# A change to a kernel

A Trainium2 kernel in Tile. Each change is traced through the code before it is run; then its result is given, and at the end why.

## The inputs

The reference program's inputs, by name, type and shape:

~~~text
x: float32 [4, 1024, 256]
ctx_1024: float32 [4, 77, 256]
mask_BxS2_ik1: int32 [4, 77]
g_xattn: float32 [2]
g_ffn: float32 [2]
L0_ffn_gate_w: float32 [8, 256]
L0_ffn_gate_b: float32 [8]
L0_ffn_w1: float32 [8, 256, 256]
L0_ffn_b1: float32 [8, 256]
L0_ffn_w3: float32 [8, 256, 256]
L0_ffn_b3: float32 [8, 256]
L0_ffn_w2: float32 [8, 256, 256]
L0_ffn_b2: float32 [8, 256]
L0_ffn_ws1: float32 [512, 256]
L0_ffn_bs1: float32 [512]
L0_ffn_ws3: float32 [512, 256]
L0_ffn_bs3: float32 [512]
L0_ffn_ws2: float32 [256, 512]
L0_ffn_bs2: float32 [256]
L1_xattn_Wq: float32 [256, 16]
L1_xattn_bq: float32 [16]
L1_xattn_Wk: float32 [256, 16]
L1_xattn_bk: float32 [16]
L1_xattn_Wv: float32 [256, 16]
L1_xattn_bv: float32 [16]
L1_xattn_Wo: float32 [256, 256]
L1_xattn_bo: float32 [256]
L1_ffn_w_gate: int32 [768, 256]
L1_ffn_w_up: int32 [768, 256]
L1_ffn_w_down: int32 [256, 768]
~~~

## The kernel

This version passes the check below. Parts that the changes do not touch are left out, as marked.

~~~python
from collections import deque
from contextlib import ExitStack, nullcontext
import concourse.bass as bass
import concourse.tile as tile
from concourse import mybir
from concourse._compat import with_exitstack
from concourse.masks import make_identity
F32 = mybir.dt.float32
F32R = mybir.dt.float32r
I32 = mybir.dt.int32
U32 = mybir.dt.uint32
AF = mybir.ActivationFunctionType
ALU = mybir.AluOpType
AX = mybir.AxisListType
PSUM = bass.MemoryType.PSUM
P = 128
B, S, D = 4, 1024, 256
SK = 77
DC = D // P
NT = S // P
BLK = 512
TB = BLK // P
NB = S // BLK
E = 8
SH = 2
EI = 256
IC = EI // P
FG = 3
DH = 16
HEADS = D // DH
TS = 256
TT = TS // P
NTILES = (2 * B * S + E * (TS - 1)) // TS
CAPR = B * S + TS
W = D + 2 * E
FAR = 16384.0
ROWS = E * CAPR + E * TS
NEG = -1.0e10
BIG = 3.0e38
UPPER_HALF = 0xFFFFF000
@with_exitstack
def kernel_body(
    ctx: ExitStack,
    tc: tile.TileContext,
    x: bass.AP,
    context: bass.AP,
    mask: bass.AP,
    g_xattn: bass.AP,
# ... lines 49 to 75 left out
):
    nc = tc.nc
    const = ctx.enter_context(tc.tile_pool(name="const", bufs=1))
    xp = ctx.enter_context(tc.tile_pool(name="x", bufs=1))
    wp = ctx.enter_context(tc.tile_pool(name="weights", bufs=1))
    big = ctx.enter_context(tc.tile_pool(name="big", bufs=6))
    xnp = ctx.enter_context(tc.tile_pool(name="xn", bufs=3))
    work = ctx.enter_context(tc.tile_pool(name="work", bufs=7))
    small = ctx.enter_context(tc.tile_pool(name="small", bufs=2))
    ps_up = ctx.enter_context(tc.tile_pool(name="ps_up", bufs=4, space=PSUM))
    ps_dn = ctx.enter_context(tc.tile_pool(name="ps_dn", bufs=2, space=PSUM))
    ps_tp = ctx.enter_context(tc.tile_pool(name="ps_tp", bufs=2, space=PSUM))
    ident = const.tile([P, P], F32, name="ident")
    make_identity(nc, ident)
    xs = [xp.tile([P, NT, D], F32, tag=f"x{b}", name=f"x{b}") for b in range(B)]
    x_v = x.rearrange("b (p t) d -> b p t d", p=P)
    out_v = out.rearrange("b (p t) d -> b p t d", p=P)
    cv = const.tile([SK, B, D], F32, name="cv")
    mask_i = const.tile([SK, B], I32, name="mask_i")
    tg_in = const.tile([P, 4], F32, name="tg_in")
    gw = const.tile([P, DC, E], F32, name="gw")
    gb = const.tile([E, 1], F32, name="gb")
    nc.sync.dma_start(xs[0][:, : NT // 2], x_v[0][:, : NT // 2])
    nc.scalar.dma_start(cv, context.rearrange("b k d -> k b d"))
    nc.sync.dma_start(xs[0][:, NT // 2 :], x_v[0][:, NT // 2 :])
    nc.scalar.dma_start(mask_i, mask.rearrange("b k -> k b"))
    nc.scalar.dma_start(tg_in[:, 0:2], g_xattn.partition_broadcast(P))
# ... lines 103 to 105 left out
    for b in range(1, B):
        nc.sync.dma_start(xs[b], x_v[b])
    b13 = const.tile([P, 2, E, IC], F32, name="b13")
    bs13 = const.tile([P, 2, SH, IC], F32, name="bs13")
    for i, (r, sh) in enumerate(((b1, bs1), (b3, bs3))):
        nc.scalar.dma_start(bs13[:, i], sh)
        nc.scalar.dma_start(b13[:, i], r)
    b2_sb = const.tile([E + 1, D], F32, name="b2_sb")
    nc.scalar.dma_start(b2_sb[:E], b2)
    nc.scalar.dma_start(b2_sb[E : E + 1], bs2)
    ws1_sb, ws3_sb, ws2_sb = [], [], []
    for g in range(SH):
        for sb, src, n in zip((ws1_sb, ws3_sb, ws2_sb), (ws1, ws3, ws2), ("ws1", "ws3", "ws2")):
            t = wp.tile([P, 2, EI], F32, tag=f"{n}_{g}", name=f"{n}_{g}")
            nc.sync.dma_start(t, src[:, g])
            sb.append(t)
    wq_sb = const.tile([P, DC, DH], F32, name="wq_sb")
    wk_sb = const.tile([P, DC, DH], F32, name="wk_sb")
    wv_sb = const.tile([P, DC, DH], F32, name="wv_sb")
    bqkv = const.tile([DH, 3], F32, name="bqkv")
    for i, (t, w, bias) in enumerate(((wq_sb, wq, bq), (wk_sb, wk, bk), (wv_sb, wv, bv))):
        nc.sync.dma_start(t, w)
        nc.sync.dma_start(bqkv[:, i : i + 1], bias)
    wo_sb = work.tile([P, DC, D], F32, tag="t2k", name="wo_sb")
    nc.sync.dma_start(wo_sb, wo)
    bo_sb = const.tile([1, D], F32, name="bo_sb")
    nc.sync.dma_start(bo_sb, bo)
    mhalf = const.tile([P, TB], F32, name="mhalf")
    nc.vector.memset(mhalf, -0.5)
    order = const.tile([P, 1, E], F32, name="order")
    for e in range(E):
        nc.vector.memset(order[:, :, e : e + 1], float(E - e))
    upper = const.tile([P, P], F32, name="upper")
    nc.gpsimd.memset(upper, 1.0)
    nc.gpsimd.affine_select(
        out=upper, in_=upper, pattern=[[1, P]], compare_op=ALU.is_gt, fill=0.0, base=0,
        channel_multiplier=-1,
    )
    ones_sq = const.tile([P, P], F32, name="ones_sq")
    nc.vector.memset(ones_sq, 1.0)
    carry = const.tile([P, 1, E], F32, name="carry0")
    for e in range(E):
        nc.vector.memset(carry[:, :, e : e + 1], float(e * (CAPR // P)))
    steps = const.tile([P, 1, B * S // TS], F32, name="steps")
    nc.gpsimd.iota(
        steps, pattern=[[0, 1], [TS, B * S // TS]], base=0, channel_multiplier=0,
        allow_small_or_imprecise_dtypes=True,
    )
    numbers = const.tile([P, NTILES, 1], F32, name="numbers")
    nc.gpsimd.iota(
        numbers, pattern=[[1, NTILES], [0, 1]], base=0, channel_multiplier=0,
        allow_small_or_imprecise_dtypes=True,
    )
    zero_row = const.tile([P, 1, W], F32, name="zero_row")
    nc.vector.memset(zero_row, 0.0)
    zero = zero_row.to_broadcast([P, TT, W])
    token = const.tile([P, B, NT, 1], F32, name="token")
    nc.gpsimd.iota(
        token, pattern=[[S, B], [1, NT], [0, 1]], base=-int(FAR), channel_multiplier=NT,
        allow_small_or_imprecise_dtypes=True,
# ... lines 166 to 168 left out
    def disjoint(key, ins):
        tc.declare_no_dep(ins.ins, group=key, reason="rows of their own")
        tc.add_to_no_dep_group(key, ins.ins)
    def zero_rest():
        for i in range(E):
            rows = slice(E * CAPR + i * TS, E * CAPR + (i + 1) * TS)
            disjoint("xg", nc.sync.dma_start(
                xg[rows].rearrange("(p tt) d -> p tt d", tt=TT), zero
            ))
    tg = const.tile([P, 4], F32, name="tg")
    nc.scalar.activation(tg, tg_in, AF.Tanh)
    tg_x0, tg_x1, tg_f0, tg_f1 = (tg[:, i : i + 1] for i in range(4))
    m01 = const.tile([SK, B], F32, name="m01")
    nc.vector.tensor_scalar(m01, mask_i, 0.0, None, ALU.not_equal)
    neg = const.tile([SK, B], F32, name="neg")
    nc.vector.tensor_scalar(neg, m01, 1.0, -NEG, ALU.subtract, ALU.mult)
    cT = const.tile([P, DC, B * SK], F32, name="cT")
    def context_T():
        for dc in range(DC):
            pt = ps_tp.tile([P, BLK], F32, tag="tp", name=f"pt_c{dc}")
            for b in range(B):
                nc.tensor.transpose(
                    pt[:, b * SK : (b + 1) * SK],
                    cv[:, b, dc * P : (dc + 1) * P],
                    ident[:SK, :SK],
                )
            nc.vector.tensor_copy(cT[:, dc], pt[:, : B * SK])
    dense, aside = deque(), deque()
    spare = [0.0]
    def fill(us):
        spare[0] += us
        while dense and spare[0] >= dense[0][0] / 2:
            cost, work_item = dense.popleft()
            spare[0] -= cost
            work_item()
        if not dense:
            spare[0] = 0.0
    def slot(us, n=2):
        fill(us)
        for _ in range(min(n, len(aside))):
            aside.popleft()()
    def drain():
        while dense:
            dense.popleft()[1]()
        spare[0] = 0.0
    rows, later = {}, {}
    def stats(b, blk, name):
        mv = small.tile([P, TB, 2], F32, tag="mv", name=f"mv_{name}{b}_{blk}", bufs=6)
        for tt in range(TB):
            st = small.tile([P, 6], F32, tag="st", name=f"st_{name}{b}_{blk}_{tt}", bufs=4)
            nc.vector.bn_stats(st, xs[b][:, blk * TB + tt])
            nc.vector.bn_aggr(mv[:, tt], st)
        ve = small.tile([P, TB], F32, tag="ve", name=f"ve_{name}{b}_{blk}")
        nc.gpsimd.tensor_scalar(ve, mv[:, :, 1], 1e-5, None, ALU.add)
        rs = small.tile([P, TB], F32, tag="rs", name=f"rs_{name}{b}_{blk}", bufs=6)
        nc.gpsimd.tensor_tensor(rs, ve, mhalf, ALU.pow)
        nb = small.tile([P, TB], F32, tag="nb", name=f"nb_{name}{b}_{blk}", bufs=6)
        nc.gpsimd.tensor_tensor(nb, mv[:, :, 0], rs, ALU.mult)
        nc.gpsimd.tensor_scalar(nb, nb, -1.0, None, ALU.mult)
        return rs, nb
    def normalized(b, blk, name, rs, nb):
        if name == "b" and blk == 0:
            rows[b] = xnp.tile([P, NT, W], F32, tag="rows", name=f"rows{b}", bufs=2)
        if name in "cd" and blk == 0:
            later[name, b] = xnp.tile([P, NT, W], F32, tag="rows", name=f"xn_{name}{b}", bufs=2)
        xns = []
        for tt in range(TB):
            if name == "b":
                xn = rows[b][:, blk * TB + tt, :D]
            elif name in "cd":
                xn = later[name, b][:, blk * TB + tt, :D]
            else:
                xn = xnp.tile([P, D], F32, tag="xn", name=f"xn_{name}{b}_{blk}_{tt}", bufs=6)
            nc.scalar.activation(
                xn, xs[b][:, blk * TB + tt], AF.Identity,
                bias=nb[:, tt : tt + 1], scale=rs[:, tt : tt + 1],
            )
            xns.append(xn)
        return xns
    def turned(xns, name):
        pts = [ps_tp.tile([P, BLK], F32, tag="tp", name=f"pt_{name}_{dc}") for dc in range(DC)]
        for tt in range(TB):
            for dc in range(DC):
                nc.tensor.transpose(
                    pts[dc][:, tt * P : (tt + 1) * P], xns[tt][:, dc * P : (dc + 1) * P], ident
                )
        return pts
    def transposed(b, name):
        t = big.tile([P, NB, DC, BLK], F32, tag="big", name=f"xnT_{name}{b}")
        return [t[:, blk] for blk in range(NB)]
    blocks = [(b, blk) for b in range(B) for blk in range(NB)]
    xnTs, xns_a, xns_b, xns_c, xns_d = {}, {}, {}, {}, {}
    xnT_a, score, prob, probT, ln = {}, {}, {}, {}, {}
    xns = {"a": xns_a, "b": xns_b, "c": xns_c, "d": xns_d}
    def ln1(name, n):
        ln[name, n] = stats(*blocks[n], name)
    def ln2(name, n):
        xns[name][n] = normalized(*blocks[n], name, *ln.pop((name, n)))
    def a2(n):
        b, blk = blocks[n]
        if blk == 0:
            xnT_a[b] = transposed(b, "a")
        pts = turned(xns_a.pop(n), f"a{n}")
        nc.scalar.copy(xnT_a[b][blk][:, 0], pts[0])
        nc.vector.tensor_copy(xnT_a[b][blk][:, 1], pts[1])
    def a3(n):
        b, blk = blocks[n]
        scT = ps_up.tile([P, BLK], F32, tag="up", name=f"scT{n}")
        for dc in range(DC):
            nc.tensor.matmul(
                scT[:SK],
                lhsT=cT[:, dc, b * SK : (b + 1) * SK],
                rhs=xnT_a[b][blk][:, dc],
                start=(dc == 0),
                stop=(dc == DC - 1),
            )
        score[n] = work.tile([SK, BLK], F32, tag="t2k", name=f"scs{n}")
        nc.scalar.activation(
            score[n], scT[:SK], AF.Identity, bias=neg[:, b : b + 1], scale=m01[:, b : b + 1]
        )
    def a4(n):
        scs = score.pop(n)
        sc = ps_tp.tile([P, BLK], F32, tag="tp", name=f"sc{n}")
        for tt in range(TB):
            nc.tensor.transpose(
                sc[:, tt * SK : (tt + 1) * SK], scs[:, tt * P : (tt + 1) * P], ident[:SK, :SK]
            )
        nmx = small.tile([P, TB], F32, tag="nmx", name=f"nmx{n}")
        nc.vector.tensor_reduce(
            nmx,
            sc[:, : TB * SK].rearrange("p (t k) -> p t k", k=SK),
            AX.X,
            ALU.max,
            negate=True,
        )
        pr = work.tile([P, TB, SK], F32, tag="pr", name=f"pr{n}", bufs=2)
        sm = small.tile([P, TB], F32, tag="sm", name=f"sm{n}", bufs=4)
        for tt in range(TB):
            nc.scalar.activation(
                pr[:, tt],
                sc[:, tt * SK : (tt + 1) * SK],
                AF.Exp,
                bias=nmx[:, tt : tt + 1],
                accum_out=sm[:, tt : tt + 1],
            )
        prob[n] = pr, sm
    def a5(n):
        pr, sm = prob.pop(n)
        pt = ps_tp.tile([P, BLK], F32, tag="tp", name=f"pt_p{n}")
        for tt in range(TB):
            nc.tensor.transpose(pt[:SK, tt * P : (tt + 1) * P], pr[:, tt], ident)
        prT = work.tile([SK, BLK], F32, tag="gT", name=f"prT{n}", bufs=3)
        nc.vector.tensor_copy(prT, pt[:SK])
        probT[n] = prT, sm
    def a6(n):
        b, blk = blocks[n]
        prT, sm = probT.pop(n)
        rr = small.tile([P, TB], F32, tag="rr", name=f"rr{n}", bufs=2)
        nc.vector.reciprocal(rr, sm)
        nc.vector.tensor_scalar(rr, rr, tg_x0, None, ALU.mult)
        for t in range(blk * TB, (blk + 1) * TB, 2):
            o = ps_dn.tile([P, 2, D], F32, tag="dn", name=f"pv{n}_{t}")
            for j in range(2):
                tt = t + j - blk * TB
                nc.tensor.matmul(
                    o[:, j], lhsT=prT[:, tt * P : (tt + 1) * P], rhs=cv[:, b],
                    start=True, stop=True,
                )
            for j in range(2):
                tt = t + j - blk * TB
                nc.vector.scalar_tensor_tensor(
                    xs[b][:, t + j], o[:, j], rr[:, tt : tt + 1], xs[b][:, t + j],
                    ALU.mult, ALU.add,
                )
    gates = []
    logits = {}
    def b2_(n):
        b, blk = blocks[n]
        if blk == 0:
            xnTs[b] = transposed(b, "b")
        pts = turned(xns_b[n], f"b{n}")
        nc.scalar.copy(xnTs[b][blk][:, 0], pts[0])
        nc.vector.tensor_copy(xnTs[b][blk][:, 1], pts[1])
    def b3_(n):
        b, blk = blocks[n]
        plT = ps_up.tile([P, BLK], F32, tag="up", name=f"plT{n}")
        for dc in range(DC):
            nc.tensor.matmul(
                plT[:E], lhsT=gw[:, dc], rhs=xnTs[b][blk][:, dc],
                start=(dc == 0), stop=(dc == DC - 1),
            )
        lgT = work.tile([E, BLK], F32, tag="gT", name=f"lgT{n}", bufs=3)
        nc.scalar.activation(lgT, plT[:E], AF.Identity, bias=gb)
        logits[n] = lgT
    def b4_(n):
        b, blk = blocks[n]
        lgT = logits.pop(n)
        pl = ps_dn.tile([P, TB, E], F32, tag="dn", name=f"pl{n}")
        for tt in range(TB):
            nc.tensor.transpose(pl[:, tt], lgT[:, tt * P : (tt + 1) * P], ident[:E, :E])
        if blk == 0:
            logits[b, "lg"] = small.tile([P, NT, E], F32, tag="r_lg", name=f"r_lg{b}")
        nc.vector.tensor_copy(logits[b, "lg"][:, blk * TB : (blk + 1) * TB], pl)
    ranked, weighed = {}, {}
    def routing(b):
        nonlocal carry
        def new(n, shape=(P, NT, E)):
            return small.tile(list(shape), F32, tag=f"r_{n}", name=f"r_{n}{b}", bufs=1)
        def wide(a):
            return a.to_broadcast([P, NT, E])
        lg = logits.pop((b, "lg"))
        hot = small.tile([P, 2, NT, E], F32, tag="hot", name=f"hot{b}")
# ... lines 381 to 406 left out
        carry = const.tile([P, 1, E], F32, name=f"carry{b + 1}")
# ... lines 408 to 412 left out
    def weights(b):
        acc, s2, hot = ranked[b]
        ex = weighed.pop(b)
        def wide(a):
            return a.to_broadcast([P, NT, E])
        def new(n, shape=(P, NT, E)):
            return small.tile(list(shape), F32, tag=f"r_{n}", name=f"r_{n}{b}", bufs=1)
# ... lines 420 to 424 left out
        g = const.tile([P, NT, E + 1], F32, name=f"gate{b}")
# ... lines 426 to 432 left out
    def ranks(b):
        acc, s2, hot = ranked.pop(b)
        rank = ps_dn.tile([P, D], F32, tag="dn", name=f"rank{b}")
        flat = "p t e -> p (t e)"
        nc.tensor.matmul(
            rank[:, : NT * E], lhsT=upper, rhs=acc[:, 4:].rearrange(flat), start=True, stop=False
        )
        nc.tensor.matmul(
            rank[:, : NT * E], lhsT=ones_sq, rhs=s2.rearrange(flat), start=False, stop=True
        )
        at = small.tile([P, 2, NT, E], F32, tag="r_at", name=f"r_at{b}", bufs=1)
        for k in range(2):
            nc.vector.tensor_mul(
                at[:, k], hot[:, k], rank[:, : NT * E].rearrange("p (t e) -> p t e", e=E)
            )
        place_f = small.tile([P, 2, NT, 1], F32, tag="place_f", name=f"place_f{b}")
        nc.vector.tensor_reduce(place_f, at, AX.X, ALU.add)
        place = small.tile([P, 2, NT, 1], I32, tag="place", name=f"place{b}")
        nc.vector.tensor_copy(place, place_f)
        def scatter(t, k):
            disjoint("xg", nc.gpsimd.indirect_dma_start(
                out=xg,
                out_offset=bass.IndirectOffsetOnAxis(ap=place[:, k, t], axis=0),
                in_=rows[b][:, t],
                in_offset=None,
            ))
        for t in range(NT):
            for k in range(2):
                aside.append(lambda t=t, k=k: scatter(t, k))
    tiles = {}
    def tile_table():
        pc = ps_dn.tile([P, D], F32, tag="dn", name="ends")
        nc.tensor.matmul(pc[:, :E], lhsT=ones_sq, rhs=carry[:, 0], start=True, stop=True)
        ends_i = const.tile([P, E], I32, name="ends_i")
        nc.vector.tensor_copy(ends_i, pc[:, :E])
        cnt = const.tile([P, E, 1], F32, name="cnt")
# ... lines 469 to 472 left out
        more = small.tile([P, E, B * S // TS], F32, tag="tbl", name="more", bufs=2)
# ... lines 474 to 476 left out
        need = const.tile([P, E, 1], F32, name="need")
        nc.vector.tensor_reduce(need, more, AX.X, ALU.add)
        end = const.tile([P, 1, E], F32, name="end")
# ... lines 480 to 484 left out
        past = small.tile([P, NTILES, E], F32, tag="tbl", name="past", bufs=2)
# ... lines 486 to 488 left out
        ej = const.tile([P, NTILES, 1], F32, name="ej")
        nc.vector.tensor_reduce(ej, past, AX.X, ALU.add)
        of = small.tile([P, NTILES, E], F32, tag="tbl", name="of", bufs=2)
        nc.vector.tensor_mul(of, past, need.rearrange("p e o -> p o e").to_broadcast(wide))
        tb = const.tile([P, NTILES, 1], F32, name="tb")
        nc.vector.tensor_reduce(tb, of, AX.X, ALU.add)
        row = const.tile([P, NTILES, 1], F32, name="row")
# ... lines 496 to 498 left out
        table = const.tile([P, NTILES, 2], I32, name="table")
        nc.vector.tensor_copy(table[:, :, 0:1], row)
        nc.vector.tensor_scalar(table[:, :, 1:2], ej, float(E - 1), None, ALU.min)
        tiles.update(table=table)
# ... lines 503 to 510 left out
        own4 = const.tile([P, NTILES, 1, E], F32, name="own")
        own = own4[:, :, 0]
        last = const.tile([P, 1, E], F32, name="last")
        nc.vector.tensor_scalar(last, order, -1.0, float(E), ALU.mult, ALU.add)
        nc.vector.tensor_tensor(own, last.to_broadcast(wide), ej.to_broadcast(wide), ALU.is_equal)
        bt = const.tile([P, 2, IC, NTILES, 1], F32, name="bt")
        for i in range(2):
            for ic in range(IC):
                of = small.tile([P, NTILES, E], F32, tag="tbl", name=f"of{i}_{ic}", bufs=2)
# ... lines 520 to 524 left out
        tiles.update(bt=bt, own=own4)
    begun = []
    def tile_load(j):
        with tc.issue_after(begun[-2].ins) if len(begun) > 1 else nullcontext():
            return tile_load_now(j)
    def tile_load_now(j):
        table = tiles["table"]
        row = nc.sync.value_load(table[0:1, j, 0:1], min_val=0, max_val=ROWS - TS)
        t = big.tile([P, TT * W + 6 * EI], F32, tag="big", name=f"rows_and_weights{j}")
        xr = t[:, : TT * W].rearrange("p (tt d) -> p tt d", tt=TT)
        w = t[:, TT * W :].rearrange("p (i c n) -> p i c n", i=3, n=EI)
        nc.sync.dma_start(xr, xg[bass.ds(row, TS)].rearrange("(p tt) d -> p tt d", tt=TT))
        e = nc.sync.value_load(table[0:1, j, 1:2], min_val=0, max_val=E - 1)
        for i, src in enumerate((w1, w3, w2)):
            ins = nc.sync.dma_start(w[:, i : i + 1], src[:, bass.ds(e, 1)])
        begun.append(ins)
        return xr, [w[:, i] for i in range(3)]
    def tile_places(j, xr):
        each = small.tile([P, TT, 2, E], F32, tag="each", name=f"each{j}", bufs=3)
        nc.vector.tensor_mul(
            each,
            xr[:, :, D:].rearrange("p tt (w e) -> p tt w e", w=2),
            tiles["own"][:, j : j + 1].to_broadcast([P, TT, 2, E]),
        )
        at = small.tile([P, TT, 2], F32, tag="rowat", name=f"rowat{j}", bufs=4)
        nc.vector.tensor_reduce(at, each, AX.X, ALU.add)
        place = small.tile([P, TT], I32, tag="rowplace", name=f"rowplace{j}", bufs=4)
        nc.vector.tensor_scalar(place, at[:, :, 1], FAR, None, ALU.add)
        return at, place
    def tile_transposed(j, xr):
        pt = ps_tp.tile([P, DC, TS], F32, tag="tp", name=f"pt_r{j}")
        for dc in range(DC):
            for tt in range(TT):
                nc.tensor.transpose(
                    pt[:, dc, tt * P : (tt + 1) * P], xr[:, tt, dc * P : (dc + 1) * P], ident
                )
        xrT = work.tile([P, DC, TS], F32, tag="t2k", name=f"xrT{j}")
        nc.vector.tensor_copy(xrT, pt)
        return xrT
    def tile_up(j, xrT, w):
        bt = tiles["bt"]
        ps = []
        for n, wa in (("pa", w[0]), ("pc", w[1])):
            o = ps_up.tile([P, IC, TS], F32, tag="up", name=f"{n}_r{j}")
# ... lines 569 to 578 left out
        hr = work.tile([P, IC, TS], F32, tag="t2k", name=f"hr{j}")
        for ic in range(IC):
            s = work.tile([P, TS], F32, tag="sr", bufs=3, name=f"sr{j}_{ic}")
# ... lines 582 to 586 left out
    def tile_down(j, hr, w, at, place):
        o = ps_dn.tile([P, TT, D], F32, tag="dn", name=f"y_r{j}")
        for tt in range(TT):
# ... lines 590 to 597 left out
        y = work.tile([P, TT, D], F32, tag="t2k", name=f"yr{j}")
        for tt in range(TT):
            nc.scalar.activation(y[:, tt], o[:, tt], AF.Identity, scale=at[:, tt, 0:1])
        for tt in range(TT):
            disjoint("yg", nc.gpsimd.indirect_dma_start(
                out=yg,
                out_offset=bass.IndirectOffsetOnAxis(ap=place[:, tt : tt + 1], axis=0),
                in_=y[:, tt],
                in_offset=None,
                bounds_check=2 * B * S - 1,
                oob_is_err=False,
            ))
    def routed():
        ahead = 4
        loaded = [tile_load(j) for j in range(ahead)]
        xrT = tile_transposed(0, loaded[0][0])
        behind = None
        for j in range(NTILES):
            if j + ahead < NTILES:
                loaded.append(tile_load(j + ahead))
            xr, w = loaded[j]
            if j + 1 < NTILES:
                nxt = tile_transposed(j + 1, loaded[j + 1][0])
            at = tile_places(j, xr)
            hr = tile_up(j, xrT, w)
            xrT = nxt
            if behind is not None:
                tile_down(*behind)
            behind = (j, hr, w, *at)
        tile_down(*behind)
    def combine(b):
        for k in range(2):
            place = slice((k * B + b) * S, (k * B + b + 1) * S)
            for blk in range(NB):
                ts = slice(blk * TB, (blk + 1) * TB)
                nc.gpsimd.dma_start(
                    xs[b][:, ts],
                    yg[place].rearrange("(p t) d -> p t d", p=P)[:, ts],
                    accum_op=ALU.add,
                )
    hTs = {}
    def shared_up(n):
        b, blk = blocks[n]
        hTs[n] = []
        for g in range(SH):
            for ic in range(IC):
                ps = {}
                def first(g=g, ic=ic, ps=ps):
                    if ic == 0:
                        hTs[n].append(
                            work.tile([P, IC, BLK], F32, tag="hT", name=f"hT{n}_{g}", bufs=6)
                        )
                    ps["a"] = product("pa_s", ws1_sb[g], g, ic)
                def second(g=g, ic=ic, ps=ps):
                    pc = product("pc_s", ws3_sb[g], g, ic)
                    s = work.tile([P, BLK], F32, tag="t2k", name=f"s_s{n}_{g}_{ic}")
                    nc.scalar.activation(s, ps["a"], AF.Silu, bias=bs13[:, 0, g, ic : ic + 1])
                    nc.vector.scalar_tensor_tensor(
                        hTs[n][g][:, ic], pc, bs13[:, 1, g, ic : ic + 1], s, ALU.add, ALU.mult
                    )
                def product(name, w, g, ic):
                    o = ps_up.tile([P, BLK], F32, tag="up", name=f"{name}{n}_{g}_{ic}")
                    for dc in range(DC):
                        nc.tensor.matmul(
                            o,
                            lhsT=w[:, dc, ic * P : (ic + 1) * P],
                            rhs=xnTs[b][blk][:, dc],
                            start=(dc == 0),
                            stop=(dc == DC - 1),
                        )
                    return o
                dense.append((1.72, first))
                dense.append((1.72, second))
    def shared_down(n):
        b, blk = blocks[n]
        gTs = []
        def turn_gates():
            pt = ps_tp.tile([P, BLK], F32, tag="tp", name=f"pt_g{n}")
            for tt in range(TB):
                nc.tensor.transpose(
                    pt[: E + 1, tt * P : (tt + 1) * P], gates[b][:, blk * TB + tt], ident
                )
            gT = work.tile([E + 1, BLK], F32, tag="gT", name=f"gT{n}", bufs=3)
            nc.vector.tensor_copy(gT, pt[: E + 1])
            gTs.append(gT)
        def down(h):
            o = ps_dn.tile([P, 2, D], F32, tag="dn", name=f"y_s{n}_{h}")
            for j in range(2):
                cols = slice((2 * h + j) * P, (2 * h + j + 1) * P)
                nc.tensor.matmul(o[:, j], lhsT=gTs[0][:, cols], rhs=b2_sb, start=True, stop=False)
                for i in range(SH * IC):
                    nc.tensor.matmul(
                        o[:, j],
                        lhsT=hTs[n][i // IC][:, i % IC, cols],
                        rhs=ws2_sb[i // IC][:, i % IC],
                        start=False,
                        stop=(i == SH * IC - 1),
                    )
            t = blk * TB + 2 * h
            nc.vector.scalar_tensor_tensor(
                xs[b][:, t : t + 2], o, tg_f0, xs[b][:, t : t + 2], ALU.mult, ALU.add
            )
        dense.append((0.5, turn_gates))
        for h in range(TB // 2):
            dense.append((4.3, lambda h=h: down(h)))
    vT = const.tile([DH, B * SK], F32, name="vT")
    keys = const.tile([P, DC, B * SK], F32, name="keys")
    key_bias = const.tile([SK, B], F32, name="key_bias")
    wos = const.tile([DH, D], F32, name="wos")
    pT = const.tile([SK + 1, S], F32, name="pT")
    vw = [const.tile([SK + 1, D], F32, name=f"vw{i}") for i in range(2)]
    isd = 1.0 / float(DH) ** 0.5
    def attention1_setup():
        kT = work.tile([P, BLK], F32, tag="t2k", name="kT")
        for i, (w, to) in enumerate(((wk_sb, kT[:DH, : B * SK]), (wv_sb, vT))):
            o = ps_up.tile([P, BLK], F32, tag="up", name=f"pkv{i}")
            for dc in range(DC):
                nc.tensor.matmul(
                    o[:DH, : B * SK], lhsT=w[:, dc], rhs=cT[:, dc],
                    start=(dc == 0), stop=(dc == DC - 1),
                )
            nc.vector.tensor_scalar(
                to, o[:DH, : B * SK], bqkv[:, i + 1 : i + 2], None, ALU.add
            )
        o = ps_tp.tile([P, BLK], F32, tag="tp", name="pt_wq")
        for dc in range(DC):
            nc.tensor.transpose(o[:DH, dc * P : (dc + 1) * P], wq_sb[:, dc], ident)
        wqT = work.tile([P, BLK], F32, tag="t2k", name="wqT")
        nc.vector.tensor_copy(wqT[:DH, :D], o[:DH, :D])
        for dc in range(DC):
            o = ps_up.tile([P, BLK], F32, tag="up", name=f"pkeys{dc}")
            nc.tensor.matmul(
                o[:, : B * SK], lhsT=wqT[:DH, dc * P : (dc + 1) * P], rhs=kT[:DH, : B * SK],
                start=True, stop=True,
            )
            nc.vector.tensor_scalar(keys[:, dc], o[:, : B * SK], isd, None, ALU.mult)
        o = ps_dn.tile([P, D], F32, tag="dn", name="pkb")
        for b in range(B):
            nc.tensor.matmul(
                o[:SK, b : b + 1], lhsT=kT[:DH, b * SK : (b + 1) * SK], rhs=bqkv[:, 0:1],
                start=True, stop=True,
            )
        nc.vector.tensor_scalar(key_bias, o[:SK, :B], isd, None, ALU.mult)
        pick = const.tile([P, DH], F32, name="pick")
        nc.vector.tensor_reduce(pick, ident.rearrange("p (h d) -> p d h", d=DH), AX.X, ALU.add)
        o = ps_dn.tile([P, D], F32, tag="dn", name="pwos")
        for dc in range(DC):
            nc.tensor.matmul(
                o[:DH], lhsT=pick, rhs=wo_sb[:, dc], start=(dc == 0), stop=(dc == DC - 1)
            )
        nc.vector.tensor_copy(wos, o[:DH])
        bo_tg = work.tile([P, BLK], F32, tag="t2k", name="bo_tg")
        nc.vector.tensor_scalar(bo_tg[:1, :D], bo_sb, tg_x1[0:1], None, ALU.mult)
        nc.vector.memset(pT[SK // 32 * 32 :], 1.0)
        for v in vw:
            nc.sync.dma_start(v[SK:], bo_tg[:1, :D])
    xnT_c, mxs, vws, halved = {}, {}, {}, {}
    def c2(n):
        b, blk = blocks[n]
        if blk == 0:
            xnT_c[n], xnT_c[n + 1] = transposed(b, "c")
        pts = turned(xns_c.pop(n), f"c{n}")
        nc.scalar.copy(xnT_c[n][:, 0], pts[0])
        nc.vector.tensor_copy(xnT_c[n][:, 1], pts[1])
    def c4(n):
        b, blk = blocks[n]
        xnT = xnT_c.pop(n)
        if blk == 0:
            mxs[b] = small.tile([SK, NB], F32, tag="mx2", name=f"mx2_{b}")
        sc = ps_up.tile([P, BLK], F32, tag="up", name=f"sq{n}")
        for dc in range(DC):
            nc.tensor.matmul(
                sc[:SK], lhsT=keys[:, dc, b * SK : (b + 1) * SK], rhs=xnT[:, dc],
                start=(dc == 0), stop=(dc == DC - 1),
            )
        half = pT[:SK, blk * BLK : (blk + 1) * BLK]
        nc.scalar.activation(half, sc[:SK], AF.Identity, bias=key_bias[:, b : b + 1])
        nc.vector.reduce_max(mxs[b][:, blk : blk + 1], half, axis=AX.X)
    def c5(b):
        nmx = small.tile([SK, 1], F32, tag="nmx2", name=f"nmx2_{b}")
        nc.vector.tensor_reduce(nmx, mxs.pop(b), AX.X, ALU.max, negate=True)
        sm2 = small.tile([SK, NB], F32, tag="sm2", name=f"sm2_{b}")
        for blk in range(NB):
            half = pT[:SK, blk * BLK : (blk + 1) * BLK]
            nc.scalar.activation(
                half, half, AF.Exp, bias=nmx, accum_out=sm2[:, blk : blk + 1]
            )
        rs2 = small.tile([SK, 1], F32, tag="rs2", name=f"rs2_{b}")
        nc.vector.reduce_sum(rs2, sm2, axis=AX.X)
        nc.vector.reciprocal(rs2, rs2)
        nc.vector.tensor_mul(rs2, rs2, tg_x1[:SK])
        vws[b] = rs2
    def c6(b):
        pv = ps_up.tile([P, D], F32, tag="up", name=f"pvw{b}")
        nc.tensor.matmul(
            pv[:SK], lhsT=vT[:, b * SK : (b + 1) * SK], rhs=wos, start=True, stop=True
        )
        nc.vector.tensor_scalar(vw[b % 2][:SK], pv[:SK], vws[b], None, ALU.mult)
    def c7(b, t):
        o = ps_tp.tile([P, 2, D], F32, tag="tp", name=f"pc{b}_{t}")
        for j in range(2):
            nc.tensor.matmul(
                o[:, j], lhsT=pT[:, (t + j) * P : (t + j + 1) * P], rhs=vw[b % 2],
                start=True, stop=True,
            )
        nc.vector.tensor_add(xs[b][:, t : t + 2], o, xs[b][:, t : t + 2])
    wg_sb, wu_sb, wd_sb = {}, {}, {}
    SCALE = 1.0 / 127.0
    tg_f1s = const.tile([P, 1], F32, name="tg_f1s")
    def dequantize(g):
        for sb, src, place in (
            (wg_sb, wg_int, "ws1"), (wu_sb, wu_int, "ws3"), (wd_sb, wd_int, "ws2")
        ):
            i = work.tile([P, 2, EI], I32, tag="t2k", name=f"{place}_int{g}")
            nc.sync.dma_start(i, src[:, g])
            sb[g] = wp.tile([P, 2, EI], F32R, tag=f"{place}_{g}", name=f"{place}_last{g}")
            nc.vector.tensor_copy(sb[g], i)
    def halves(value, cut, upper, rest):
        nc.vector.tensor_scalar(
            cut.bitcast(U32), value.bitcast(U32), UPPER_HALF, None, ALU.bitwise_and
        )
        nc.scalar.copy(upper, cut)
        nc.gpsimd.tensor_tensor(rest, value, cut, ALU.subtract)
    def d2(n):
        pts = turned(xns_d.pop(n), f"d{n}")
        xp = big.tile([P, DC, 2, BLK], F32R, tag="big", name=f"xp{n}")
        for dc in range(DC):
            x4 = work.tile([P, BLK], F32, tag="t2k", name=f"x4_{n}_{dc}")
            nc.scalar.copy(x4, pts[dc])
            xm = work.tile([P, BLK], F32, tag="t2k", name=f"xm{n}_{dc}")
            halves(x4, xm, xp[:, dc, 0], xp[:, dc, 1])
        halved[n] = xp
    GO = (2, 0, 1)
    late, casts = deque(), []
    def last_layer(n):
        b, blk = blocks[n]
        ys = []
        def up(i):
            g, cols = GO[i // IC], slice(i % IC * P, (i % IC + 1) * P)
            pa = ps_up.tile([P, BLK], F32, tag="up", name=f"pa_f{n}_{i}")
            pc = ps_up.tile([P, BLK], F32, tag="up", name=f"pc_f{n}_{i}")
            for o, w in ((pa, wg_sb[g]), (pc, wu_sb[g])):
                for dc in range(DC):
                    for part in range(2):
                        nc.tensor.matmul(
                            o, lhsT=w[:, dc, cols], rhs=halved[n][:, dc, part],
                            start=(dc == 0 and part == 0), stop=(dc == DC - 1 and part == 1),
                        )
            s = work.tile([P, BLK], F32, tag="t2k", name=f"s_f{n}_{i}")
            nc.scalar.activation(s, pa, AF.Silu, scale=SCALE)
            h = work.tile([P, BLK], F32, tag="t2k", name=f"h_f{n}_{i}")
            nc.vector.scalar_tensor_tensor(h, pc, SCALE, s, ALU.mult, ALU.mult)
            hm = work.tile([P, BLK], F32, tag="t2k", name=f"hm_f{n}_{i}")
            hh = work.tile([P, 2, BLK], F32R, tag="hT", name=f"hh{n}_{i}", bufs=6)
            nc.vector.tensor_scalar(
                hm.bitcast(U32), h.bitcast(U32), UPPER_HALF, None, ALU.bitwise_and
            )
            nc.gpsimd.tensor_tensor(hh[:, 1], h, hm, ALU.subtract)
            if casts:
                casts.pop()()
            casts.append(lambda: nc.scalar.copy(hh[:, 0], hm))
            halved[n, i] = hh
        def down(i):
            if i == 0:
                for dc in range(DC):
                    ys.append(ps_dn.tile([P, BLK], F32, tag="dn", name=f"yT_f{n}_{dc}"))
            hh = halved.pop((n, i))
            if i == FG * IC - 1 and casts and n == len(blocks) - 1:
                casts.pop()()
            for dc, y in enumerate(ys):
                for part in range(2):
                    nc.tensor.matmul(
                        y,
                        lhsT=wd_sb[GO[i // IC]][:, i % IC, dc * P : (dc + 1) * P],
                        rhs=hh[:, part],
                        start=(i == 0 and part == 0),
                        stop=(i == FG * IC - 1 and part == 1),
                    )
            if i == FG * IC - 1:
                for dc in range(DC):
                    t = work.tile([P, BLK], F32, tag="t2k", name=f"yT{n}_{dc}")
                    nc.scalar.activation(t, ys[dc], AF.Identity, scale=tg_f1s)
                    ys[dc] = t
        def back(half):
            pt = ps_tp.tile([P, 2, D], F32, tag="tp", name=f"pt_y{n}_{half}")
            for j in range(2):
                tt = 2 * half + j
                for dc in range(DC):
                    nc.tensor.transpose(
                        pt[:, j, dc * P : (dc + 1) * P], ys[dc][:, tt * P : (tt + 1) * P], ident
                    )
            ts = slice(blk * TB + 2 * half, blk * TB + 2 * half + 2)
            nc.vector.tensor_add(xs[b][:, ts], pt, xs[b][:, ts])
            if half == 1:
                ts = slice(blk * TB, (blk + 1) * TB)
                nc.sync.dma_start(out_v[b][:, ts], xs[b][:, ts])
        n_ic, behind = FG * IC, 2
        for i in range(n_ic):
            dense.append((1.9, lambda i=i: up(i)))
            for _ in range(min(len(late), 1 if i < behind else 2)):
                dense.append(late.popleft())
            if i >= behind:
                dense.append((0.95, lambda i=i: down(i - behind)))
        for i in range(n_ic - behind, n_ic):
            late.append((0.95, lambda i=i: down(i)))
        late.append((0.6, lambda: back(0)))
        late.append((0.6, lambda: back(1)))
    def first_attention():
        us = 1.75
        for n in (0, 1):
            ln1("a", n)
        ln2("a", 0)
        context_T()
        a2(0)
        ln2("a", 1)
        a3(0)
        ln1("a", 2)
        a2(1)
        a3(1)
        a4(0)
        ln2("a", 2)
        a4(1)
        a5(0)
        a2(2)
        a6(0)
        ln1("b", 0)
        a5(1)
        a3(2)
        a6(1)
        ln1("b", 1)
        a4(2)
        ln2("b", 0)
        ln1("a", 3)
        a5(2)
        a6(2)
        ln1("b", 2)
        ln2("a", 3)
        zero_rest()
        rounds = [(3, 0), (4, 1), (5, 2), (6, 3), (7, 4, 5), (None, 6), (None, 7)]
        for r, (n, *ms) in enumerate(rounds):
            a = n is not None
            more = rounds[r + 1] if r + 1 < len(rounds) else ()
            if a:
                a2(n)
                slot(us)
                a3(n)
                slot(us)
            for i, m in enumerate(ms):
                b2_(m)
                shared_up(m)
                slot(us)
                if a and i == 0:
                    a4(n)
                slot(us)
                b3_(m)
                slot(us)
                if a and i == 0:
                    a5(n)
                b4_(m)
                slot(us)
                if m % NB == NB - 1:
                    routing(m // NB)
                    slot(us)
            if a:
                a6(n)
                ln1("b", n)
                slot(us)
            for m in ms:
                if m % NB == NB - 1:
                    b = m // NB
                    weights(b)
                    slot(us)
                    ranks(b)
                    slot(us)
                    for blk in range(NB):
                        shared_down(b * NB + blk)
            for m in more[1:]:
                ln2("b", m)
            if a and n + 1 < len(blocks):
                ln1("a", n + 1)
                slot(us)
                ln2("a", n + 1)
            slot(us)
    def second_attention(b):
        us = 2.9
        n0 = b * NB
        if b + 1 < B:
            combine(b + 1)
        for step in (c2, c4):
            for n in (n0, n0 + 1):
                step(n)
                slot(us)
        c5(b)
        slot(us)
        if b + 1 < B:
            ln1("c", n0 + 2)
        c6(b)
        slot(us)
        if b + 1 < B:
            ln1("c", n0 + 3)
        slot(us / 2)
        for t in range(0, NT, 2):
            c7(b, t)
            if t == NT // 2 - 2:
                ln1("d", n0)
            slot(us / 2)
        ln1("d", n0 + 1)
        ln2("d", n0)
        slot(us)
        d2(n0)
        slot(us)
        ln2("d", n0 + 1)
        slot(us)
        d2(n0 + 1)
        if b + 1 < B:
            ln2("c", n0 + 2)
            ln2("c", n0 + 3)
    engines = {mybir.EngineType.PE, mybir.EngineType.Activation, mybir.EngineType.DVE}
    with tc.manual_schedule(engines=engines):
        first_attention()
        tile_table()
        attention1_setup()
        slot(12.0)
        routed()
        combine(0)
        dequantize(GO[0])
        nc.vector.tensor_scalar(tg_f1s, tg_f1, SCALE, None, ALU.mult)
        slot(20.0)
        for n in range(NB):
            ln1("c", n)
            slot(3.0)
        for n in range(NB):
            ln2("c", n)
        for b in range(B):
            second_attention(b)
            if b == 0:
                drain()
                for g in GO[1:]:
                    dequantize(g)
            for blk in range(NB):
                last_layer(b * NB + blk)
        dense.extend(late)
        drain()
def _in_major(w, groups):
    n = w.shape[0] // groups
    return w.reshape(groups, n, 2, 128).transpose(3, 0, 2, 1)
def _hidden_major(w, groups):
    return w.reshape(w.shape[0], groups, 2, 128).transpose(3, 1, 2, 0)
def _per_hidden(v, groups):
    return v.reshape(groups, 2, 128).transpose(2, 0, 1)
def kernel(**inputs):
# ... lines 1049 to 1055 left out
    laid = {
        "x": i["x"],
        "context": i["ctx_1024"],
        "mask": i["mask_BxS2_ik1"],
        "g_xattn": i["g_xattn"],
# ... lines 1061 to 1089 left out
    for name, a in laid.items():
        a = _np.ascontiguousarray(a)
        arrays[f"in_{name}_dram"] = a
        args.append(
            nc.dram_tensor(
# ... lines 1095 to 1097 left out
    args.append(
        nc.dram_tensor("out_0_dram", i["x"].shape, F32, kind="ExternalOutput").ap()
# ... lines 1100 to 1105 left out
~~~

## The check

Each version is built for the chip and then run in the instruction-level simulator with its race detector on. The run must end, and the outputs must be finite and agree with the reference within bounds. A version can fail by a data race, a semaphore race, a deadlock, NaN or inf, wrong values, a read of memory that it has not written, or a refusal by the build. The simulator fills memory that was never written with NaN and refuses most reads of bytes that still belong to an earlier tile. Tile gives a tile its slot at its first write; tiles of one tag take their slots in the order in which the code first writes them, while other ready work may be reordered; a deadlock over slots is found when the kernel is built.

## Change 1, to the kernel above

~~~diff
--- before.py
+++ after.py
@@ -90,13 +90,13 @@
     xs = [xp.tile([P, NT, D], F32, tag=f"x{b}", name=f"x{b}") for b in range(B)]
     x_v = x.rearrange("b (p t) d -> b p t d", p=P)
     out_v = out.rearrange("b (p t) d -> b p t d", p=P)
-    cv = const.tile([SK, B, D], F32, name="cv")
+    cv = work.tile([SK, B, D], F32, tag="cv", name="cv", bufs=1)
     mask_i = const.tile([SK, B], I32, name="mask_i")
     tg_in = const.tile([P, 4], F32, name="tg_in")
     gw = const.tile([P, DC, E], F32, name="gw")
     gb = const.tile([E, 1], F32, name="gb")
     nc.sync.dma_start(xs[0][:, : NT // 2], x_v[0][:, : NT // 2])
-    nc.scalar.dma_start(cv, context.rearrange("b k d -> k b d"))
+    nc.sync.dma_start(cv, context.rearrange("b k d -> k b d"))
     nc.sync.dma_start(xs[0][:, NT // 2 :], x_v[0][:, NT // 2 :])
     nc.scalar.dma_start(mask_i, mask.rearrange("b k -> k b"))
     nc.scalar.dma_start(tg_in[:, 0:2], g_xattn.partition_broadcast(P))
@@ -238,7 +238,7 @@
             elif name in "cd":
                 xn = later[name, b][:, blk * TB + tt, :D]
             else:
-                xn = xnp.tile([P, D], F32, tag="xn", name=f"xn_{name}{b}_{blk}_{tt}", bufs=6)
+                xn = xnp.tile([P, D], F32, tag="xn", name=f"xn_{name}{b}_{blk}_{tt}", bufs=8)
             nc.scalar.activation(
                 xn, xs[b][:, blk * TB + tt], AF.Identity,
                 bias=nb[:, tt : tt + 1], scale=rs[:, tt : tt + 1],
@@ -645,7 +645,7 @@
                 def first(g=g, ic=ic, ps=ps):
                     if ic == 0:
                         hTs[n].append(
-                            work.tile([P, IC, BLK], F32, tag="hT", name=f"hT{n}_{g}", bufs=6)
+                            work.tile([P, IC, BLK], F32, tag="hT", name=f"hT{n}_{g}", bufs=5)
                         )
                     ps["a"] = product("pa_s", ws1_sb[g], g, ic)
                 def second(g=g, ic=ic, ps=ps):
@@ -668,23 +668,26 @@
                     return o
                 dense.append((1.72, first))
                 dense.append((1.72, second))
-    def shared_down(n):
-        b, blk = blocks[n]
-        gTs = []
-        def turn_gates():
-            pt = ps_tp.tile([P, BLK], F32, tag="tp", name=f"pt_g{n}")
+    gTs = {}
+    def turn_gates(b):
+        gTs[b] = work.tile([E + 1, S], F32, tag="gates", name=f"gT{b}", bufs=2)
+        for blk in range(NB):
+            pt = ps_tp.tile([P, BLK], F32, tag="tp", name=f"pt_g{b}_{blk}")
             for tt in range(TB):
                 nc.tensor.transpose(
                     pt[: E + 1, tt * P : (tt + 1) * P], gates[b][:, blk * TB + tt], ident
                 )
-            gT = work.tile([E + 1, BLK], F32, tag="gT", name=f"gT{n}", bufs=3)
-            nc.vector.tensor_copy(gT, pt[: E + 1])
-            gTs.append(gT)
+            nc.vector.tensor_copy(gTs[b][:, blk * BLK : (blk + 1) * BLK], pt[: E + 1])
+    def shared_down(n):
+        b, blk = blocks[n]
         def down(h):
             o = ps_dn.tile([P, 2, D], F32, tag="dn", name=f"y_s{n}_{h}")
             for j in range(2):
                 cols = slice((2 * h + j) * P, (2 * h + j + 1) * P)
-                nc.tensor.matmul(o[:, j], lhsT=gTs[0][:, cols], rhs=b2_sb, start=True, stop=False)
+                here = slice(blk * BLK + (2 * h + j) * P, blk * BLK + (2 * h + j + 1) * P)
+                nc.tensor.matmul(
+                    o[:, j], lhsT=gTs[b][:, here], rhs=b2_sb, start=True, stop=False
+                )
                 for i in range(SH * IC):
                     nc.tensor.matmul(
                         o[:, j],
@@ -697,14 +700,13 @@
             nc.vector.scalar_tensor_tensor(
                 xs[b][:, t : t + 2], o, tg_f0, xs[b][:, t : t + 2], ALU.mult, ALU.add
             )
-        dense.append((0.5, turn_gates))
         for h in range(TB // 2):
             dense.append((4.3, lambda h=h: down(h)))
     vT = const.tile([DH, B * SK], F32, name="vT")
     keys = const.tile([P, DC, B * SK], F32, name="keys")
     key_bias = const.tile([SK, B], F32, name="key_bias")
     wos = const.tile([DH, D], F32, name="wos")
-    pT = const.tile([SK + 1, S], F32, name="pT")
+    second = {}
     vw = [const.tile([SK + 1, D], F32, name=f"vw{i}") for i in range(2)]
     isd = 1.0 / float(DH) ** 0.5
     def attention1_setup():
@@ -748,6 +750,7 @@
         nc.vector.tensor_copy(wos, o[:DH])
         bo_tg = work.tile([P, BLK], F32, tag="t2k", name="bo_tg")
         nc.vector.tensor_scalar(bo_tg[:1, :D], bo_sb, tg_x1[0:1], None, ALU.mult)
+        second["pT"] = pT = work.tile([SK + 1, S], F32, tag="cv", name="pT", bufs=1)
         nc.vector.memset(pT[SK // 32 * 32 :], 1.0)
         for v in vw:
             nc.sync.dma_start(v[SK:], bo_tg[:1, :D])
@@ -770,7 +773,7 @@
                 sc[:SK], lhsT=keys[:, dc, b * SK : (b + 1) * SK], rhs=xnT[:, dc],
                 start=(dc == 0), stop=(dc == DC - 1),
             )
-        half = pT[:SK, blk * BLK : (blk + 1) * BLK]
+        half = second["pT"][:SK, blk * BLK : (blk + 1) * BLK]
         nc.scalar.activation(half, sc[:SK], AF.Identity, bias=key_bias[:, b : b + 1])
         nc.vector.reduce_max(mxs[b][:, blk : blk + 1], half, axis=AX.X)
     def c5(b):
@@ -778,7 +781,7 @@
         nc.vector.tensor_reduce(nmx, mxs.pop(b), AX.X, ALU.max, negate=True)
         sm2 = small.tile([SK, NB], F32, tag="sm2", name=f"sm2_{b}")
         for blk in range(NB):
-            half = pT[:SK, blk * BLK : (blk + 1) * BLK]
+            half = second["pT"][:SK, blk * BLK : (blk + 1) * BLK]
             nc.scalar.activation(
                 half, half, AF.Exp, bias=nmx, accum_out=sm2[:, blk : blk + 1]
             )
@@ -797,7 +800,7 @@
         o = ps_tp.tile([P, 2, D], F32, tag="tp", name=f"pc{b}_{t}")
         for j in range(2):
             nc.tensor.matmul(
-                o[:, j], lhsT=pT[:, (t + j) * P : (t + j + 1) * P], rhs=vw[b % 2],
+                o[:, j], lhsT=second["pT"][:, (t + j) * P : (t + j + 1) * P], rhs=vw[b % 2],
                 start=True, stop=True,
             )
         nc.vector.tensor_add(xs[b][:, t : t + 2], o, xs[b][:, t : t + 2])
@@ -810,7 +813,10 @@
         ):
             i = work.tile([P, 2, EI], I32, tag="t2k", name=f"{place}_int{g}")
             nc.sync.dma_start(i, src[:, g])
-            sb[g] = wp.tile([P, 2, EI], F32R, tag=f"{place}_{g}", name=f"{place}_last{g}")
+            if g < SH:
+                sb[g] = wp.tile([P, 2, EI], F32R, tag=f"{place}_{g}", name=f"{place}_last{g}")
+            else:
+                sb[g] = work.tile([P, 2, EI], F32R, tag="gT", name=f"{place}_last{g}", bufs=3)
             nc.vector.tensor_copy(sb[g], i)
     def halves(value, cut, upper, rest):
         nc.vector.tensor_scalar(
@@ -848,7 +854,7 @@
             h = work.tile([P, BLK], F32, tag="t2k", name=f"h_f{n}_{i}")
             nc.vector.scalar_tensor_tensor(h, pc, SCALE, s, ALU.mult, ALU.mult)
             hm = work.tile([P, BLK], F32, tag="t2k", name=f"hm_f{n}_{i}")
-            hh = work.tile([P, 2, BLK], F32R, tag="hT", name=f"hh{n}_{i}", bufs=6)
+            hh = work.tile([P, 2, BLK], F32R, tag="hT", name=f"hh{n}_{i}", bufs=5)
             nc.vector.tensor_scalar(
                 hm.bitcast(U32), h.bitcast(U32), UPPER_HALF, None, ALU.bitwise_and
             )
@@ -903,15 +909,15 @@
         late.append((0.6, lambda: back(0)))
         late.append((0.6, lambda: back(1)))
     def first_attention():
-        us = 1.75
+        us = 1.1
         for n in (0, 1):
             ln1("a", n)
         ln2("a", 0)
+        a2(0)
         context_T()
-        a2(0)
         ln2("a", 1)
+        ln1("a", 2)
         a3(0)
-        ln1("a", 2)
         a2(1)
         a3(1)
         a4(0)
@@ -919,6 +925,7 @@
         a4(1)
         a5(0)
         a2(2)
+        ln1("a", 3)
         a6(0)
         ln1("b", 0)
         a5(1)
@@ -926,12 +933,12 @@
         a6(1)
         ln1("b", 1)
         a4(2)
+        ln2("a", 3)
         ln2("b", 0)
-        ln1("a", 3)
         a5(2)
         a6(2)
         ln1("b", 2)
-        ln2("a", 3)
+        ln1("a", 4)
         zero_rest()
         rounds = [(3, 0), (4, 1), (5, 2), (6, 3), (7, 4, 5), (None, 6), (None, 7)]
         for r, (n, *ms) in enumerate(rounds):
@@ -953,6 +960,8 @@
                 slot(us)
                 if a and i == 0:
                     a5(n)
+                    if n + 1 < len(blocks):
+                        ln2("a", n + 1)
                 b4_(m)
                 slot(us)
                 if m % NB == NB - 1:
@@ -969,33 +978,35 @@
                     slot(us)
                     ranks(b)
                     slot(us)
+                    turn_gates(b)
+                    slot(us)
                     for blk in range(NB):
                         shared_down(b * NB + blk)
             for m in more[1:]:
                 ln2("b", m)
-            if a and n + 1 < len(blocks):
-                ln1("a", n + 1)
-                slot(us)
-                ln2("a", n + 1)
+            if a and n + 2 < len(blocks):
+                ln1("a", n + 2)
             slot(us)
     def second_attention(b):
         us = 2.9
         n0 = b * NB
+        c2(n0)
+        slot(us)
+        c2(n0 + 1)
+        slot(us)
         if b + 1 < B:
-            combine(b + 1)
-        for step in (c2, c4):
-            for n in (n0, n0 + 1):
-                step(n)
-                slot(us)
+            ln1("c", n0 + 2)
+        c4(n0)
+        slot(us)
+        c4(n0 + 1)
+        slot(us)
         c5(b)
         slot(us)
         if b + 1 < B:
-            ln1("c", n0 + 2)
+            ln1("c", n0 + 3)
+        slot(us)
         c6(b)
         slot(us)
-        if b + 1 < B:
-            ln1("c", n0 + 3)
-        slot(us / 2)
         for t in range(0, NT, 2):
             c7(b, t)
             if t == NT // 2 - 2:
@@ -1005,21 +1016,24 @@
         ln2("d", n0)
         slot(us)
         d2(n0)
+        if b + 1 < B:
+            ln2("c", n0 + 2)
+        ln2("d", n0 + 1)
         slot(us)
-        ln2("d", n0 + 1)
         slot(us)
         d2(n0 + 1)
         if b + 1 < B:
-            ln2("c", n0 + 2)
             ln2("c", n0 + 3)
+        slot(us)
     engines = {mybir.EngineType.PE, mybir.EngineType.Activation, mybir.EngineType.DVE}
     with tc.manual_schedule(engines=engines):
         first_attention()
         tile_table()
         attention1_setup()
-        slot(12.0)
+        slot(20.0)
         routed()
         combine(0)
+        combine(1)
         dequantize(GO[0])
         nc.vector.tensor_scalar(tg_f1s, tg_f1, SCALE, None, ALU.mult)
         slot(20.0)
@@ -1032,6 +1046,8 @@
             second_attention(b)
             if b == 0:
                 drain()
+                combine(2)
+                combine(3)
                 for g in GO[1:]:
                     dequantize(g)
             for blk in range(NB):
~~~

### Trace

1. The hunks, in diff order.
   - `cv` moves from `const` to `work`, tag "cv", bufs=1, and its load moves to the sync queue.
   - Tag "xn" goes from 6 to 8 bufs.
   - Tag "hT" goes from 6 to 5 bufs, in `shared_up` and in `last_layer`.
   - `turn_gates` becomes a direct call per batch. It writes `gTs[b]` of [9, 1024], tag "gates", bufs=2. `down` reads `gTs[b][:, here]`, and the dense entry for `turn_gates` goes.
   - `pT` becomes `second["pT"]`, tag "cv", with its readers renamed.
   - `dequantize` puts the three g=2 tiles in tag "gT".
   - `first_attention`: `us` 1.75 becomes 1.1, the ln1/ln2 calls move, one slot goes, and a `turn_gates(b)` slot comes.
   - `second_attention`: ln1 and ln2 are reordered and `combine` leaves.
   - Top level: `slot(20.0)`, and the `combine` calls are placed by hand.

2. `cv` and `pT` in one slot. `cv` is 4·256·4 = 4096 bytes and `pT` 1024·4 = 4096. The readers of `cv` are `context_T` and every `a6`, all issued within `first_attention`. `pT` is first written by the memset in `attention1_setup`, later in the code. Rows 64..77 get 1.0, `c4` fills rows 0..76 of both halves, and row 77 stays 1.0 for `c7`. `def second` inside `shared_up` is local to it, so the dict is not shadowed where `c4`, `c5` and `c7` use it. Closed.

3. Space. `const` loses 8 KiB. `work` gains 4 (cv) + 8 (gates) and loses 4 (hT). "xn" adds 2 KiB. `wp` loses three 2 KiB tags for g=2. The net is about -4 KiB, so no overflow arises here.

4. "gT" for g=2. [P, 2, 256] in 4 bytes is 2 KiB, the size of `prT`. Three tiles take three slots for good. The later code has no `prT` or `lgT`, and `turn_gates` left this tag. Closed.

5. Tag "hT" with 5 slots. The dense order is up0, up1, down0, down1, up2, and so on: four tiles are live before down0, and two are released per block. In `last_layer`, `down(i - behind)` follows `up(i)`, so hh i, i-1 and i-2 are live: three. Across blocks, hh4, hh5 and the new hh0 again make three. `drain()` separates the two uses. Five suffice.

6. Statistics with 6 slots of "rs" and "nb". After ln1 a4 the live ones are b1, b2 and a4. At the end of round 0 they are b2, b3, a5; round 1: b3, b4, a6; round 2: b4, b5, a7. At most four are live at once inside a round. Each `ln2` has its `ln1` before it: ln2 a4 in round 0 after the explicit `ln1("a", 4)`, ln2 a5 in round 1 after round 0's `ln1("a", n + 2)`. "xn" holds at most about two blocks of 4. Closed.

7. "gates" with bufs=2. `gTs[2]` takes the slot of `gTs[0]`, and `gTs[3]` that of `gTs[1]`. A slot is free only after all its readers, the `down` items, which sit in `dense` and are issued by `fill` as time is granted. Question: are the downs of batch 1 issued before `turn_gates(3)`?

8. Dense by hand. Each batch queues 16 items of 1.72 = 27.52 and 4 of 4.3 = 17.2, together 44.72. An item leaves when `spare[0] >= dense[0][0] / 2`. Slots counted from the first `shared_up`, 1.1 each:
   - round 0: 4 + a6 + end = 6.
   - round 1: 2 + 4 + routing + a6 + weights + ranks + turn + end = 12, total 18.
   - round 2: 2 + 4 + 1 + 1 = 8, total 26.
   - round 3: 12, total 38, which is 41.8.
   - round 4: `turn_gates(2)` comes after 2 + 8 + 1 + 1 + 2 = 14 more, at 52 slots = 57.2. Batch 0's four downs end at 44.72, so `gTs[0]` has had its readers. With the turn and end slots, 54.
   - round 5: 4 + 1, total 59.
   - round 6: 4 + routing + weights + ranks = 7, total 66, which is 72.6, then `turn_gates(3)`.

   The queue never empties in between (8.8 granted against 13.76 queued when up1 arrives), so `spare` is not reset.

9. At 72.6 the popped items are batch 0 (44.72) and up2, up3 (27.52), sum 72.24. The next is a down of cost 4.3, which needs 2.15 spare; there is 0.36. So none of the four downs of blocks 2 and 3 has been issued. `turn_gates(3)` then issues `nc.vector.tensor_copy(gTs[b][:, blk * BLK : ...], pt[: E + 1])`, the first write of the third-from-free tile: both slots belong to `gTs[1]` (unread) and `gTs[2]` (unread). The left-out lines of `routing` and `weights` are not seen, but `us` is local to `first_attention`, and every printed pacing call stands there.

10. Can the wait resolve? `tc.manual_schedule(engines=engines)` holds PE, Activation and DVE to the code's order. DVE stops at that copy until all four downs of batch 1 have read `gTs[1]`. Next in PE order: after the turn slot 73.7 grants 1.46, nothing pops; the end slot, 74.8, gives 2.56, and down(2, h=0) is issued. Its result in "dn" is evacuated by `nc.vector.scalar_tensor_tensor`, behind the stuck copy. Then come `tile_table` (a second "dn" tile, evacuated by DVE) and `attention1_setup`, whose `pkeys` matmuls need `kT` and `wqT`, both written by DVE behind the copy. The remaining downs are only issued at `slot(20.0)`, after these. PE therefore waits on DVE and DVE on PE. Even without the setup, four "dn" tiles cannot pass through 2 bufs with DVE stopped. The cycle is closed on the printed lines.

11. The old form escaped this: `turn_gates` was itself a dense item, directly ahead of its own block's downs, so its slot reuse followed the queue's order.

12. Remaining places. "rows" with 2 bufs: rows2 is written at the end of round 3, and the 16 scatters of batch 0 leave by the fifth slot of round 2. In `second_attention`, d0 and c1 occupy the two slots after c0's `c2` calls, and d1 follows `d2` of d0. `combine(1)` only adds to `xs[1]`, and Tile orders same-tile accesses. `ln1("c", 2)` comes after far more than 89.4 of granted time, so batch 1's downs precede it. Nothing else is found.

13. Weighing. The one fault is step 10's cycle over the "gates" slots, fixed by the code's order and met when the kernel is built, before any value is computed. The forecast is a slot deadlock reported at the build. The remaining doubt is a pacing call in unprinted lines, which would have to grant more than ten further microseconds.

Verdict before the run: it deadlocks (chance of passing: 6 in 100).

### Result

The version deadlocked.

~~~text
DeadlockException: Deadlock detected!
Tile gT3_1839 (needed by I-1845, InstTensorCopy from kernel.py::680) is waiting for a slot of tag 'gates' of pool 'work' (bufs=2); all of that tag's slots are held by gT1_1337, gT2_1623.
Tile y_s2_1_1904 (needed by I-1905, InstMatmult from kernel.py::688) is waiting for a slot of tag 'dn' of pool 'ps_dn' (bufs=2); all of that tag's slots are held by ends_1876, y_s2_0_1858.
If the tiles on a line above must be live at the same time, raise bufs= for their tag or give some of them another tag.
  line 1117, in kernel: with _tile.TileContext(nc) as tc:
~~~

## Trying a fix

Step 10 found this cycle: `gT3`'s first copy, I-1845, lacks a `gates` slot behind `gT1` and `gT2`, while `y_s2_1` lacks a `dn` slot behind `ends` and `y_s2_0`. A third `gates` buffer lets `gT3` avoid unread tiles without delaying or regrouping `turn_gates`.

~~~diff
--- before.py
+++ after.py
@@ -671,5 +671,5 @@
     gTs = {}
     def turn_gates(b):
-        gTs[b] = work.tile([E + 1, S], F32, tag="gates", name=f"gT{b}", bufs=2)
+        gTs[b] = work.tile([E + 1, S], F32, tag="gates", name=f"gT{b}", bufs=3)
         for blk in range(NB):
             pt = ps_tp.tile([P, BLK], F32, tag="tp", name=f"pt_g{b}_{blk}")
~~~

`gT3` now takes the slot of `gT0`, whose last down leaves the queue by about 44.72 granted microseconds, against 72.6 at `turn_gates(3)`. DVE then goes on and evacuates `y_s2_0` and `ends`. The slot adds 4 KiB per partition, cancelling the change's net saving of about 4 KiB, so the total should equal the passing kernel's. A later fault hidden by this deadlock remains the main doubt; the printed slot counts show none. Chance of passing: 83 in 100.

The patched version passed the check.

The pass confirms that a third slot cures the deadlock: `gT3` no longer waits for a batch whose downs are unissued. It adds no order, keeps the whole change, and gives up 4 KiB per partition, which the run shows to fit. The run does not isolate the other hunks, and the patched version was not run on a chip. The printed code shows no second place to mend.

## Why change 1 failed

The deciding rule comes from the code and the message: engines under `tc.manual_schedule` keep code order, and a tile takes a slot of its tag only after the readers of the tile that held it. A direct write whose slot still has readers queued behind it therefore deadlocks if those readers cannot all finish while the writing engine stands still. Here they could not, because DVE also has to empty the `dn` tiles of the downs. The passing kernel before the change kept `turn_gates` in `dense`, directly ahead of its own downs.

On a chip. The build stops while the instructions are being ordered, so no program exists and nothing reaches a chip.

The trace in hindsight. The forecast was right. Steps 8 to 10 decided it, and 66 slots, 72.6 and 72.24 recount correctly.

Step 10 is false in "The remaining downs are only issued at `slot(20.0)`, after these". The message shows `y_s2_1` asking for a 'dn' slot while `ends` and `y_s2_0` hold both, so it comes before `pkb` of `attention1_setup`. Likely an unprinted line of `tile_table` issues it. PE thus stops at `y_s2_1`, not at the `pkeys` matmuls; the step's own fallback, that the "dn" tiles "cannot pass through 2 bufs with DVE stopped", is the true form.

Step 8 rested on no hidden pacing in `routing` and `weights`. The result settles that `gT1` was still held. Step 9's support for this, "every printed pacing call stands there", is too wide: `second_attention` and the top level call `slot` as well, so it holds only for the calls before `turn_gates(3)`. The patched version passed, so no second fault lay behind this one for the check.

To carry over. When a tile's write is moved out of a deferred queue while its readers stay in it, count by the pacing whether the readers of the tile whose slot it reuses are issued before the write. If not, check whether they can finish while the writing engine stands still.
